# A change to a kernel

A Trainium2 kernel in raw Bass. Each change is traced through the code before it is run; then its result is given, and at the end why.

## The inputs

From the reference program:

~~~python
kernel_name = 'mk_decoder_preln_d2_seqx_r8_96b17c'
~~~

The reference program's inputs, by name, type and shape:

~~~text
x: float32 [4, 512, 128]
ctx_1024: float32 [4, 32, 128]
mask_1xSxS2_ff0: float32 [1, 512, 32]
mask_BxS2_bf0: bool [4, 32]
L0_attn_W_in: float32 [128, 4096]
L0_attn_b_in: float32 [4096]
L0_attn_W_out: float32 [1024, 128]
L0_attn_b_out: float32 [128]
L0_xattn_kernel_q: float32 [1, 1, 128, 128]
L0_xattn_kernel_k: float32 [1, 1, 128, 128]
L0_xattn_kernel_v: float32 [1, 1, 128, 128]
L0_xattn_bias_q: float32 [128]
L0_xattn_bias_k: float32 [128]
L0_xattn_bias_v: float32 [128]
L0_ffn_q_w: float32 [128, 128]
L0_ffn_q_b: float32 [128]
L0_ffn_k_w: float32 [128, 64]
L0_ffn_k_b: float32 [64]
L0_ffn_v_w: float32 [128, 64]
L0_ffn_v_b: float32 [64]
L0_ffn_o_w: float32 [128, 128]
L0_ffn_o_b: float32 [128]
L0_ffn_router_w: float32 [128, 8]
L0_ffn_router_b: float32 [8]
L0_ffn_w1: float32 [8, 128, 256]
L0_ffn_b1: float32 [8, 256]
L0_ffn_w2: float32 [8, 256, 128]
L0_ffn_b2: float32 [8, 128]
L1_attn_wq: float32 [128, 1024]
L1_attn_wk: float32 [128, 1024]
L1_attn_wv: float32 [128, 1024]
L1_attn_wo: float32 [1024, 128]
L1_attn_q_norm_w: float32 [1024]
L1_attn_k_norm_w: float32 [1024]
L1_xattn_Wq: float32 [128, 128]
L1_xattn_bq: float32 [128]
L1_xattn_Wkv: float32 [128, 256]
L1_xattn_bkv: float32 [256]
L1_xattn_Wout: float32 [128, 128]
L1_xattn_bout: float32 [128]
L1_ffn_w_gate: float32 [352, 128]
L1_ffn_w_up: float32 [352, 128]
L1_ffn_w_down: float32 [128, 352]
~~~

## The kernel

This version passes the check below. Parts that the changes do not touch are left out, as marked.

~~~python
from contextlib import ExitStack
import numpy as np
import concourse.bass as bass
from concourse import mybir
P = 128
B = 4
S = 512
QT = S // P
CK = 32
BANK = 512
BANKS = 8
H0, E0 = 16, 64
PAIRS = H0 // 2
UNITS = B * PAIRS
EPS0 = 1e-4
HC, KPH, HDC = 16, 4, 8
GROUPS = HC // 4
# ... lines 18 to 44 left out
    for name, which in (("q", q_part), ("k", k_part)):
# ... lines 46 to 66 left out
def constant_places():
    at, places = 0, {}
    for name, a in constant_columns().items():
        places[name] = (at, a.shape[1])
        at += a.shape[1]
    return places, at
def psum_jobs():
    jobs = [(("ln", 0, b), 1, [("xt_ready", b + 1)]) for b in range(B)]
    jobs += [(("tb", 0), 1, [("bias_cols", 1)])]
    def project_keys(u):
        return [(("K", u), 1, [("k_sb", 2 * u + 2)]), (("V", u), 1, [("v_sb", u + 1)])]
    def project_queries(u):
        return [(("QA", u), 1, [("mq_scaled", 2 * u + 1), ("mq_squared", 2 * u + 1)]),
                (("QB", u), 1, [("mq_scaled", 2 * u + 2), ("mq_squared", 2 * u + 2)]),
                (("G", u), 1, [("g_sb", u + 1)])]
    def key_norms(u):
        return [(("k2", u), 1, [("k2_sb", u + 1)])]
    def weighted_values(u):
        return [(("PV", u), 1, [("h_done", u + 1)]), (("RS", u), 1, [("rs_log", u + 1)])]
    jobs += project_keys(0) + project_queries(0) + key_norms(0)
    for u in range(UNITS):
        jobs += [(("S", u, c), 1, [("guarded", 8 * u + c + 1)]) for c in range(8)]
        if u + 1 < UNITS:
            jobs += project_keys(u + 1)
        if u >= 1:
            jobs += weighted_values(u - 1)
        if u + 1 < UNITS:
# ... lines 94 to 103 stand in the diff
    jobs += [(("ln", 2, b), 1, [("xt_ready", 2 * B + b + 1)]) for b in range(B)]
    jobs += stage_c_jobs()
    jobs += stage_d_jobs()
    jobs += stage_e_jobs()
    jobs += stage_f_jobs()
    return jobs
def stage_c_jobs():
    jobs = [(("tb", 2), 1, [("expand_cols", 1)])]
    def prepare(w):
        value = [(("cV", w // GROUPS), 1, [("c_v", w // GROUPS + 1)])] if w % GROUPS == 0 else []
        return value + [(("cQ", w), 1, [("c_high", 2 * w + 1)]), (("cK", w), 1, [("c_high", 2 * w + 2)])]
    def maxima(w, i):
        return [(("cS", w, i), 2, [("c_max", 8 * w + i + 1)])]
    def turned_max(w):
        return [(("cM", w), 1, [("c_qm", w + 1)])]
    def back(w):
        b, g = divmod(w, GROUPS)
        return [(("cA", w), 1, [("c_ao", w + 1)])] + (
            [(("cT", b), 1, [("c_aot", b + 1)]), (("cO", b), 1, [("c_mla", b + 1)])] if g == GROUPS - 1 else [])
    last = B * GROUPS - 1
    jobs += prepare(0)
    for i in range(8):
        jobs += maxima(0, i)
    jobs += prepare(1) + turned_max(0)
    for w in range(last + 1):
        for i in range(8):
            if w < last:
                jobs += maxima(w + 1, i)
            jobs += [(("cP", w, i), 2, [("c_exp", 8 * w + i + 1)])]
        if w + 2 <= last:
            jobs += prepare(w + 2)
        if w < last:
# ... lines 136 to 139 left out
    jobs += back(last)
# ... lines 141 to 145 left out
    for i in range(B * NE):
# ... lines 147 to 151 left out
        b, e = divmod(i, NE)
        if b and e == 3:
            jobs += [(("ln", 3, b - 1), 1, [("xt_ready", 3 * B + b)])]
# ... lines 155 to 160 left out
def stage_d_jobs():
    jobs = [(("ln", 3, B - 1), 1, [("xt_ready", 4 * B)])] + norm_jobs(B - 1)
    jobs += [(("yt", 0, m), 1, [("xqk", m + 1)]) for m in range(2)]
    steps = B * len(TILES1)
    def start(n):
        b, ti = divmod(n, len(TILES1))
# ... lines 167 to 173 left out
    def finish(n):
        out = [(("dY", n), 2, [("d_y", n + 1)])]
        b, ti = divmod(n, len(TILES1))
        return out + ([(("out1", b), 1, [("x_new", 3 * B + b + 1)])] if ti == len(TILES1) - 1 else [])
    jobs += start(0) + start(1)
    for n in range(steps):
# ... lines 180 to 183 left out
        if n >= 8 and (n - 3) % len(TILES1) == 0:
            jobs += [(("ln", 4, n // len(TILES1) - 1), 1, [("xt_ready", 4 * B + n // len(TILES1))])]
        jobs += [(("dT", n), 2, [("d_pt", n + 1)])]
    return jobs + finish(steps - 1)
def stage_e_jobs():
    jobs = [(("eK", 0), 1, [("e_k", 1)])]
    jobs += [(("eV", b), 1, [("e_v4", b + 1)]) for b in range(B)]
    jobs += [(("ln", 4, B - 1), 1, [("xt_ready", 5 * B)])]
# ... lines 192 to 203 left out
    for n in range(steps):
        b, t = divmod(n, QT)
# ... lines 206 to 216 left out
    jobs = []
# ... lines 218 to 245 left out
def decoder_kernel(nc, a, out, stop=6):
    places, n_consts = constant_places()
    placed = place_jobs(psum_jobs())
    with ExitStack() as ctx:
# ... lines 250 to 252 left out
        def sem(name):
            if name not in sems:
                sems[name] = ctx.enter_context(nc.semaphore(name))
            return sems[name]
# ... lines 257 to 261 left out
        def full(eng, key):
            k, _, value, _ = placed[key]
            eng.wait_ge(full_sem[k], value)
# ... lines 265 to 279 left out
        BGP = sb("BGP", [P, PAIRS])
# ... lines 281 to 291 left out
        Wout = sb("Wout", [P, PAIRS, P])
# ... lines 293 to 306 left out
        W2 = sb("W2", [P, NE, 2, P])
        B2 = sb("B2", [NE, P])
        QKROW = sb("QKROW", [1, 2 * GROUPS, P])
        BQK = sb("BQK", [P, 2 * GROUPS])
        ARENA = sb("ARENA", [P, 27900])
        def carve(at, shape, dt=F32):
            n = int(np.prod(shape))
            words = n if dt == F32 else n // 2
            t = ARENA[:, at:at + words]
            if dt != F32:
                t = t.bitcast(dt)
            if len(shape) > 1:
                names = "abcd"[:len(shape)]
                t = t.rearrange(f"p ({' '.join(names)}) -> p {' '.join(names)}",
                                **{c: s for c, s in zip(names, shape)})
            return t, at + words
        HT, at = carve(0, [2, PAIRS, S])
        D, at = carve(at, [2, 2, QT, S])
        MQ, at = carve(at, [2, S])
        SK, at = carve(at, [2, S])
        KSQ, at = carve(at, [S])
        VA, at = carve(at, [3, QT, P])
        GA, at = carve(at, [3, S])
        LR, at = carve(at, [S])
        RR, at = carve(at, [S])
        GR, at = carve(at, [S])
        K2, at = carve(at, [2, QT, 2])
# ... lines 334 to 340 stand in the diff
        xtmp, at2 = carve(at2, [P])
        LT, at2 = carve(at2, [B, S])
        WX, at = carve(0, [2, GROUPS, P])
        VC, at = carve(at, [2, QT, HC, 32])
        V32, at = carve(at, [2, S])
        HI, at = carve(at, [2, S], BF16)
        R1, at = carve(at, [2, S])
        MID, at = carve(at, [2, S], BF16)
        KST, at = carve(at, [S], BF16)
        QS, at = carve(at, [2, S], BF16)
        KM, at = carve(at, [2, 4, S], BF16)
        NMX, at = carve(at, [2, QT, 4])
        RMX, at = carve(at, [QT, 4])
        TMX, at = carve(at, [2, QT, P], BF16)
        AOS, at = carve(at, [2, S])
        RCP, at = carve(at, [QT, 4])
        AOTOK, at = carve(at, [2, QT, HC * KPH])
        AOT, at = carve(at, [S])
        PT_SLOTS = 12
        PT, end = carve(at, [PT_SLOTS, 2, S])
        CT, at = carve(at, [B, S])
        ACC, at = carve(at, [2, S])
        TMP, at = carve(at, [2, S])
        H1, at = carve(at, [2, 2, S])
        RT = []
        for _ in range(12):
            t, at = carve(at, [B * QT, NE])
# ... lines 368 to 431 left out
        for at2 in (0, at):
            scratch = []
            for shape in ([4, 2 * FI // BLK], [2 * FI], [2 * FI], [2 * FI]):
                t, at2 = carve(at2, shape)
                scratch.append(t)
            X_SCRATCH.append(scratch)
        at = at2
        YQ, at = carve(at, [2, QT, P])
        XQT, at = carve(at, [B, S])
        SG, at = carve(at, [2, 2, FI])
        HF, at = carve(at, [2, FI])
        HQ, at = carve(at, [2, 2, FI])
        HQT, at = carve(at, [2, 2, 3 * P])
        for name in ("d_weights_in", "bias_in", "e_weights_in", "gram_turned", "gram", "zy", "ss", "r_log", "r_rms", "ym",
                     "xqk", "d_q", "d_k", "d_biased", "d_v", "d_max", "d_exp", "d_norm", "d_pt", "d_y", "e_k", "e_v4",
                     "e_vx", "e_kx", "e_ctx4", "e_q", "e_biased", "e_shift", "e_max", "f_rounded", "f_added", "e_exp", "e_rc", "e_p", "e_pt", "e_o", "xb4",
                     "mask_bias", "f_weights_in", "f_wq", "f_w", "f_yq", "f_x", "f_silu", "f_h", "f_hq", "f_ht", "x_final"):
            sem(name)
        for name in ("expand_rows_in", "expand_cols", "expanded", "c_init", "c_v", "c_v32", "c_high", "c_less_high", "c_mid", "c_kst", "c_qs", "c_km", "c_max",
                     "c_tmx", "c_qm", "c_exp", "c_aos", "c_ao", "c_aot", "c_mla", "r_logits", "r_shift", "r_exp",
                     "r_comb", "r_ct", "h1_ready", "acc_set", "weighed", "summed", "cw_in", "row_set", "xy"):
            sem(name)
        for b in range(B):
            sem(f"x_in{b}")
        for name in ("bv_in", "cols_in", "win_first_in", "out_done", "consts_in", "win_in", "rows_in", "bcast_in", "xw_in", "identb_ready",
                     "bias_cols", "ln_stats", "ln_log", "ln_rstd", "ln_y", "xt_ready", "dve_chain",
                     "mq_scaled", "mq_squared", "k_sb", "ksq", "v_sb", "g_sb", "k2_sb", "guarded", "rooted",
                     "logged", "w_ready", "w_paired", "w_summed", "rs_log", "rs_inv", "gr", "h_done", "x_biased", "x_new",
# ... lines 460 to 465 stand in the diff
        def tensor_c(pe, begin, done, ln_turn):
            last = B * GROUPS - 1
            pe.wait_ge(sem("expand_rows_in"), 16 * 48)
            o = begin(("tb", 2))
            for i in range(2 * GROUPS):
                mm = pe.transpose(o[:, i:i + 1], QKROW[:, i, :], ident[0:1, 0:1])
            done(mm, ("tb", 2))
            def prepare(w):
                b, g = divmod(w, GROUPS)
                if g == 0:
                    pe.wait_ge(sem("xt_ready"), 2 * B + b + 1)
                    o = begin(("cV", b))
                    for kt in range(QT):
                        mm = pe.matmul(o[:, kt * 64:kt * 64 + 64], XT[:, b, kt * P:(kt + 1) * P], VW[:],
                                       start=True, stop=True)
                    done(mm, ("cV", b))
                for side, key in enumerate(("cQ", "cK")):
                    o = begin((key, w))
                    done(pe.matmul(o, WX[:, side, g, :], XT[:, b], start=True, stop=True), (key, w))
            def maxima(w, i):
                t, jp = divmod(i, 2)
                if i == 0:
                    pe.wait_ge(sem("c_qs"), w + 1)
                    pe.wait_ge(sem("c_km"), w + 1)
                o = begin(("cS", w, i))
                for j in range(2):
                    mm = pe.matmul(o[:, j, :], QS[:, w % 2, t * P:(t + 1) * P], KM[:, w % 2, 2 * jp + j, :],
                                   start=True, stop=True)
                done(mm, ("cS", w, i))
            def turned_max(w):
                pe.wait_ge(sem("c_tmx"), w + 1)
                o = begin(("cM", w)).bitcast(BF16)
                for t in range(QT):
                    mm = pe.transpose(o[:, t * P:(t + 1) * P], TMX[:, w % 2, t, :], identb[:])
                done(mm, ("cM", w))
            def shifted(w, i):
                kp, j = divmod(i, 4)
# ... lines 503 to 509 left out
                done(mm, ("cP", w, i))
            def values(w):
                b, g = divmod(w, GROUPS)
                pe.wait_ge(sem("c_v"), b + 1)
                o = begin(("cV4", w))
                for kt in range(QT):
                    for j in range(4):
                        n = 8 * w + 4 * (kt // 2) + j
                        pe.wait_ge(sem("c_exp"), n + 1)
                        mm = pe.matmul(o[32 * j:32 * j + 32, :], VC[:, b % 2, kt, 4 * g + j, :],
                                       PT[:, n % PT_SLOTS, kt % 2, :], start=kt == 0, stop=kt == QT - 1)
                done(mm, ("cV4", w))
            def back(w):
                b, g = divmod(w, GROUPS)
                pe.wait_ge(sem("c_aos"), w + 1)
                o = begin(("cA", w))
                for t in range(QT):
                    mm = pe.transpose(o[:, t * P:(t + 1) * P], AOS[:, w % 2, t * P:(t + 1) * P], ident)
                done(mm, ("cA", w))
                if g == GROUPS - 1:
                    pe.wait_ge(sem("c_ao"), w + 1)
                    o = begin(("cT", b))
                    for t in range(QT):
                        mm = pe.transpose(o[0:64, t * P:(t + 1) * P], AOTOK[:, b % 2, t, :], ident)
                    done(mm, ("cT", b))
                    pe.wait_ge(sem("c_aot"), b + 1)
                    o = begin(("cO", b))
# ... lines 537 to 543 stand in the diff
            prepare(1)
            turned_max(0)
            for w in range(last + 1):
                for i in range(8):
                    if w < last:
                        maxima(w + 1, i)
                    shifted(w, i)
                if w + 2 <= last:
                    prepare(w + 2)
                if w < last:
                    turned_max(w + 1)
                values(w)
                if w:
                    back(w - 1)
            back(last)
            o = begin(("rt", 0))
            for b in range(B):
                pe.wait_ge(sem("c_mla"), b + 1)
                for t in range(QT):
                    n = b * QT + t
                    mm = pe.matmul(o[:, n * NE:(n + 1) * NE], XT[:, b, t * P:(t + 1) * P], RW[:], start=True, stop=True)
            done(mm, ("rt", 0))
            pe.wait_ge(sem("d_weights_in"), 80)
            for i in range(4):
                m, half = divmod(i, 2)
                o = begin(("gt", i))
                for c in range(4):
# ... lines 571 to 585 left out
            def up(i):
                b, e = divmod(i, NE)
# ... lines 588 to 591 left out
            for i in range(B * NE):
                b, e = divmod(i, NE)
# ... lines 594 to 608 left out
                if early(i, 3) is not None:
                    ln_turn(3, early(i, 3))
                if early(i, 5) is not None:
# ... lines 612 to 621 left out
        def scalar_c(act, rstd, xt_out):
            last = B * GROUPS - 1
            def prepare(w):
                g = w % GROUPS
                for side, key in enumerate(("cQ", "cK")):
# ... lines 627 to 629 left out
                    c = side * GROUPS + g
# ... lines 631 to 642 left out
            def back(w):
                b, g = divmod(w, GROUPS)
                if g == GROUPS - 1:
                    full(act, ("cT", b))
                    act.copy(AOT[0:64, :], bank(("cT", b))[0:64, :]).then_inc(sem("c_aot"), 1)
# ... lines 648 to 653 left out
            for w in range(last + 1):
# ... lines 655 to 660 left out
                if w + 2 <= last:
# ... lines 662 to 665 left out
            back(last)
            act.wait_ge(sem("r_shift"), 1)
            act.activation(RT[1], RT[0], ACT.Exp).then_inc(sem("r_exp"), 1)
            for i in range(4):
                m, half = divmod(i, 2)
                full(act, ("gt", i))
                act.copy(WT[m][:, 4 * half:4 * half + 4, :].rearrange("p c d -> p (c d)"), bank(("gt", i))
                         ).then_inc(sem("gram_turned"), 1)
            for m in range(2):
                full(act, ("gg", m))
                act.copy(GM[:, m, :], bank(("gg", m))[:, 0:P]).then_inc(sem("gram"), 1)
            for b in range(B):
                full(act, ("rc", b))
                act.copy(CT[0:NE, b], bank(("rc", b))[0:NE, :]).then_inc(sem("r_ct"), 1)
            c0 = NCOL["L0_ffn_b1"]
            for i in range(B * NE):
                for c in range(2):
                    full(act, ("h1", i, c))
                    k = c0 + 2 * (i % NE) + c
                    act.activation(H1[:, i % 2, c], bank(("h1", i, c)), ACT.Gelu, bias=BN[:, k:k + 1]
                                   ).then_inc(sem("h1_ready"), 1)
                if early(i, 1) is not None:
                    act.preload_act_table_set("natural_log_exp_and_others")
                    rstd(3, early(i, 1))
                if early(i, 4) is not None:
                    xt_out(3, early(i, 4))
                if early(i, 7) is not None:
                    act.preload_act_table_set("natural_log_exp_and_others")
                    rms(act, early(i, 7))
            for i in range(2):
                full(act, ("fW", i))
                act.copy(WGU[:, i, :], bank(("fW", i))[:, 0:FI]).then_inc(sem("f_w"), 1)
# ... lines 698 to 709 stand in the diff
                                        KW.rearrange("p (h c) -> p h c", c=KPH))):
                dst = WX[:, side].rearrange("p g (j r) -> p (g j) r", r=32)[:, :, 0:6 * KPH]
# ... lines 712 to 717 stand in the diff
                b, g = divmod(w, GROUPS)
                if g == 0:
                    full(dve, ("cV", b))
                    for kt in range(QT):
                        ins = dve.tensor_tensor(VC[:, b % 2, kt, :, 0:KPH],
                                                bank(("cV", b))[:, kt * 64:kt * 64 + 64].rearrange("p (h c) -> p h c", c=KPH),
                                                BVC.rearrange("p (h c) -> p h c", c=KPH), ALU.add)
                    ins.then_inc(sem("c_v"), 1)
                for side, name in enumerate("qk"):
                    dve.wait_ge(sem("c_high"), 2 * w + side + 1)
                    dve.scalar_tensor_tensor(out=R1[:, side], in0=HI[:, side], scalar=const(name + "_less_high"),
                                             in1=V32[:, side], op0=ALU.mult, op1=ALU.add).then_inc(sem("c_less_high"), 1)
            def stacks(w):
                for side, name in enumerate("qk"):
                    dve.wait_ge(sem("c_mid"), 2 * w + side + 1)
                    dve.scalar_tensor_tensor(out=QS[:, w % 2] if side == 0 else KST, in0=MID[:, side],
                                             scalar=const(name + "_less_mid"), in1=R1[:, side], op0=ALU.mult,
                                             op1=ALU.add).then_inc(sem("c_qs" if side == 0 else "c_kst"), 1)
                dve.wait_ge(sem("c_kst"), w + 1)
                for j in range(4):
                    ins = dve.tensor_scalar(KM[:, w % 2, j], KST, const("head_rows")[:, j:j + 1], None, ALU.mult)
                ins.then_inc(sem("c_km"), 1)
            def maxima(w):
                for i in range(8):
                    t, jp = divmod(i, 2)
                    full(dve, ("cS", w, i))
                    dve.tensor_reduce(NMX[:, w % 2, t, 2 * jp:2 * jp + 2], bank(("cS", w, i)), AX.X, ALU.max,
                                      negate=True).then_inc(sem("c_max"), 1)
            def split_maxima(w):
                dve.wait_ge(sem("c_max"), 8 * w + 8)
                part = [TMX[:, w % 2].rearrange("p t (j r) -> p t j r", r=32)[:, :, :, 24 + k] for k in range(3)]
# ... lines 749 to 757 left out
            def back(w):
                b, g = divmod(w, GROUPS)
# ... lines 760 to 776 left out
            for w in range(last + 1):
                if w < last:
                    maxima(w + 1)
                    split_maxima(w + 1)
                if w + 2 <= last:
                    prepare(w + 2)
                if w < last:
                    add_maxima(w + 1)
                if w + 2 <= last:
# ... lines 786 to 788 left out
            back(last)
# ... lines 790 to 822 left out
            for i in range(B * NE):
                b, e = divmod(i, NE)
                if early(i, 0) is not None:
                    stats(3, early(i, 0))
                if early(i, 2) is not None:
                    normalize(3, early(i, 2))
                if early(i, 6) is not None:
# ... lines 830 to 870 left out
        def norms(pe, begin, done, b):
            pe.wait_ge(sem("xt_ready"), 3 * B + b + 1)
# ... lines 873 to 878 left out
        def tensor_d(pe, begin, done, ln_turn):
            ln_turn(3, B - 1)
# ... lines 881 to 888 left out
            def start(n):
                b, ti = divmod(n, len(TILES1))
# ... lines 891 to 911 left out
            def finish(n):
                b, ti = divmod(n, len(TILES1))
# ... lines 914 to 932 left out
            for n in range(STEPS1):
# ... lines 934 to 937 left out
                if turn_next(n) is not None:
                    ln_turn(4, turn_next(n))
# ... lines 940 to 952 left out
        def scalar_d(act, rstd, xt_out):
            act.preload_act_table_set("natural_log_exp_and_others")
            rstd(3, B - 1)
            xt_out(3, B - 1)
# ... lines 957 to 961 left out
            def start(n):
                b, ti = divmod(n, len(TILES1))
# ... lines 964 to 985 left out
            for n in range(STEPS1):
                if n:
                    turned(n - 1)
                if stats_next(n - 1) is not None:
                    rstd(4, stats_next(n - 1))
# ... lines 991 to 994 left out
                if turn_next(n) is not None:
                    xt_out(4, turn_next(n))
# ... lines 997 to 1006 left out
        def vector_d(dve, link, stats, normalize, add_to_stream):
            stats(3, B - 1)
            normalize(3, B - 1)
# ... lines 1010 to 1019 left out
            def start(n):
                b, ti = divmod(n, len(TILES1))
# ... lines 1022 to 1044 left out
            def finish(n):
                b, ti = divmod(n, len(TILES1))
# ... lines 1047 to 1061 left out
            for n in range(STEPS1):
                weights(n)
                if stats_next(n - 2) is not None:
                    normalize(4, stats_next(n - 2))
# ... lines 1066 to 1069 left out
                if stats_next(n) is not None:
                    stats(4, stats_next(n))
# ... lines 1072 to 1074 left out
        def tensor_e(pe, begin, done, ln_turn):
# ... lines 1076 to 1082 left out
            ln_turn(4, B - 1)
            for b in range(B):
                pe.wait_ge(sem("xt_ready"), 4 * B + b + 1)
# ... lines 1086 to 1093 left out
            def scores(n):
                b, t = divmod(n, QT)
# ... lines 1096 to 1115 left out
            for n in range(STEPS):
                b, t = divmod(n, QT)
# ... lines 1118 to 1134 left out
        def scalar_e(act, rstd, xt_out):
# ... lines 1136 to 1140 left out
            rstd(4, B - 1)
            xt_out(4, B - 1)
# ... lines 1143 to 1146 left out
            def turned(n):
                b, t = divmod(n, QT)
# ... lines 1149 to 1154 left out
            for n in range(STEPS + 3):
                b, t = divmod(n, QT)
                if t == 1 and b >= 2:
                    rstd(5, b - 2)
# ... lines 1159 to 1174 left out
        def vector_e(dve, link, stats, normalize, add_to_stream):
# ... lines 1176 to 1193 left out
            stats(4, B - 1)
            normalize(4, B - 1)
            dve.wait_ge(sem("mask_bias"), 1)
            def shift(n):
                b, t = divmod(n, QT)
# ... lines 1199 to 1214 left out
            for n in range(STEPS + 2):
                b, t = divmod(n, QT)
# ... lines 1217 to 1220 left out
                if b >= 2 and t == 0:
# ... lines 1222 to 1224 left out
                    stats(5, b - 2)
                if b >= 2 and t == 1:
                    normalize(5, b - 2)
# ... lines 1228 to 1231 left out
            stats(5, B - 1)
        def quantize_y(dve, link, b, last=0):
# ... lines 1234 to 1238 left out
            quantize(dve, link, X_SCRATCH[1], P, Y[:, b].rearrange("p t d -> p (t d)"), S, YQ[:, b % 2].rearrange("p t d -> p (t d)"), "f_yq", last)
# ... lines 1240 to 1267 left out
        def quantize(dve, link, scratch, rows, src, n, dst, name, last=0):
# ... lines 1269 to 1274 left out
            A, M, T = (t[r, 0:n] for t in scratch[1:4])
            link(dve.tensor_reduce(amax, v, AX.X, ALU.max, apply_absolute_value=True))
            if last:
                dve.wait_ge(sem("f_hq"), last)
# ... lines 1279 to 1284 left out
            added = dve.tensor_tensor(T, A, M, ALU.add)
            if dst is None:
                added.then_inc(sem(name), 1)
                return
            link(added)
# ... lines 1290 to 1293 left out
        def tensor_f(pe, begin, done):
            pe.wait_ge(sem("f_w"), 3)
            def start(n):
                b, t = divmod(2 * n, QT)
# ... lines 1298 to 1330 left out
        def scalar_f(act, rstd):
            rstd(5, B - 1)
# ... lines 1333 to 1350 left out
        def vector_f(dve, link, normalize):
            def add(n):
                b, t = divmod(2 * n, QT)
# ... lines 1354 to 1356 left out
            for n in range(STEPSF):
# ... lines 1358 to 1367 left out
                if n == 0:
                    normalize(5, B - 1)
# ... lines 1370 to 1374 left out
        def _(sp):
# ... lines 1376 to 1411 left out
            for t in range(6):
                for side, src in enumerate((a["L0_ffn_q_b"].rearrange("(o g j c) -> o g j c", o=1, g=GROUPS, j=4)[:, :, :, 0:KPH],
                                            a["L0_ffn_k_b"].rearrange("(o g j c) -> o g j c", o=1, g=GROUPS, j=4))):
                    for g in range(GROUPS):
                        dst = QKROW[:, side * GROUPS + g, :].rearrange("o (j r) -> o j r", j=4)[:, :, t * KPH:(t + 1) * KPH]
                        sp.dma_start(dst, src[:, g]).then_inc(sem("expand_rows_in"), 16)
            if stop > 3:
                sp.wait_ge(sem("g_sb"), UNITS)
# ... lines 1420 to 1424 left out
                sp.wait_ge(sem("h_done"), UNITS)
# ... lines 1426 to 1451 left out
        def _(pe):
# ... lines 1453 to 1465 left out
            def ln_turn(k, b):
                pe.wait_ge(sem("ln_y"), k * B + b + 1)
                transposes(("ln", k, b), Y[:, b])
            def wpair(p, kind):
                return WKVG[:, kind, 2 * p:2 * p + 2, :].rearrange("p h e -> p (h e)")
            def project_keys(u):
                b, p = divmod(u, PAIRS)
# ... lines 1473 to 1479 left out
            def project_queries(u):
                b, p = divmod(u, PAIRS)
# ... lines 1482 to 1494 left out
            def scores(u):
# ... lines 1496 to 1498 left out
                for c in range(8):
                    hd, kt = divmod(c, QT)
# ... lines 1501 to 1518 left out
            def project_out(b):
                pe.wait_ge(sem("h_done"), (b + 1) * PAIRS)
                o = begin(("out0", b))
                for t in range(QT):
                    for p in range(PAIRS):
                        mm = pe.matmul(o[:, t * P:(t + 1) * P], HT[:, b % 2, p, t * P:(t + 1) * P], Wout[:, p, :],
                                       start=p == 0, stop=p == PAIRS - 1)
                done(mm, ("out0", b))
            pe.wait_ge(sem("consts_in"), 16)
            for b in range(B):
                ln_turn(0, b)
            pe.wait_ge(sem("rows_in"), 16 * 2)
            o = begin(("tb", 0))
            done(pe.transpose(o[:, 0:64], BROW[:], ident[0:64, 0:64]), ("tb", 0))
            pe.wait_ge(sem("win_first_in"), 16 * 5)
            pe.wait_ge(sem("xt_ready"), 1)
            project_keys(0)
            project_queries(0)
            key_norms(0)
            for u in range(UNITS):
                scores(u)
                if u == 0:
                    pe.wait_ge(sem("win_in"), 16 * 5)
                if u + 1 < UNITS:
                    project_keys(u + 1)
                if u >= 1:
                    weighted_values(u - 1)
                if u + 1 < UNITS:
                    project_queries(u + 1)
                    key_norms(u + 1)
                if u == 2:
# ... lines 1550 to 1555 stand in the diff
            o = begin(("tb", 1))
            done(pe.transpose(o[:, 0:N_COLS], NROW[0:N_COLS, :], ident[0:N_COLS, 0:N_COLS]), ("tb", 1))
            pe.wait_ge(sem("xw_in"), LOADS_XW)
            transposes(("xmask", 0), MSK)
            o = begin(("ctxT", 0))
            done(pe.transpose(o[:, 0:P], CTX[:], ident), ("ctxT", 0))
            pe.wait_ge(sem("ctxT_sb"), 1)
            o = begin(("xk", 0))
# ... lines 1564 to 1571 stand in the diff
                done(pe.matmul(o, XK[:, 0, :], XT[:, b], start=True, stop=True), ("xq", b))
            pe.wait_ge(sem("xk_sb"), 1)
            for b in range(B):
                pe.wait_ge(sem("xq_sb"), b + 1)
                o = begin(("xs", b))
                done(pe.matmul(o[b * CK:(b + 1) * CK, :], xkT[:, b * CK:(b + 1) * CK], xqT[:, b],
                               start=True, stop=True), ("xs", b))
            pe.wait_ge(sem("xv_sb"), 1)
            for b in range(B):
                pe.wait_ge(sem("logits"), b + 1)
                o = begin(("xo", b))
                r = slice(b * CK, (b + 1) * CK)
                for t in range(QT):
                    mm = pe.matmul(o[:, t * P:(t + 1) * P], LT[r, b, t * P:(t + 1) * P], xv[r, :],
                                   start=True, stop=True)
                done(mm, ("xo", b))
            if stop > 2:
                for b in range(B):
                    ln_turn(2, b)
                tensor_c(pe, begin, done, ln_turn)
            if stop > 3:
                tensor_d(pe, begin, done, ln_turn)
            if stop > 4:
                tensor_e(pe, begin, done, ln_turn)
            if stop > 5:
                tensor_f(pe, begin, done)
        @block.scalar
        def _(act):
            def rstd(k, b, eps="eps_ln"):
                act.wait_ge(sem("ln_stats"), k * B + b + 1)
                act.activation(RSTD[:, b, 0], MV[:, b, :, 1], ACT.Ln, bias=const(eps)).then_inc(sem("ln_log"), 1)
                act.wait_ge(sem("ln_log"), k * B + b + 1)
                act.activation(RSTD[:, b, 1], RSTD[:, b, 0], ACT.Exp, scale=-0.5).then_inc(sem("ln_rstd"), 1)
            def xt_out(k, b):
                full(act, ("ln", k, b))
                act.copy(XT[:, b], bank(("ln", k, b))).then_inc(sem("xt_ready"), 1)
            def squares(u):
                p = u % PAIRS
# ... lines 1610 to 1616 left out
                act.wait_ge(sem("guarded"), 8 * u + 4 * hd + 4)
                d = D[:, u % 2, hd].rearrange("p k q -> p (k q)")
                act.activation(d, d, ACT.Sqrt).then_inc(sem("rooted"), 1)
            def weights(u):
                act.preload_act_table_set("natural_log_exp_and_others")
                for hd in range(2):
                    d = D[:, u % 2, hd].rearrange("p k q -> p (k q)")
                    act.wait_ge(sem("rooted"), 2 * u + hd + 1)
                    act.activation(d, d, ACT.Ln, bias=const("eps_w")).then_inc(sem("logged"), 1)
                    if hd == 0 and u >= 1:
                        row_sums(u - 1)
                    if hd == 0 and u + 1 < UNITS:
                        squares(u + 1)
                for hd in range(2):
                    d = D[:, u % 2, hd].rearrange("p k q -> p (k q)")
                    act.wait_ge(sem("logged"), 2 * u + hd + 1)
                    act.activation(d, d, ACT.Exp, scale=-2.0).then_inc(sem("w_ready"), 1)
            def row_sums(u):
                full(act, ("RS", u))
                if u >= 1:
                    act.wait_ge(sem("rs_inv"), u)
                act.activation(LR, bank(("RS", u)), ACT.Ln, bias=const("eps_w")).then_inc(sem("rs_log"), 1)
                act.wait_ge(sem("rs_log"), u + 1)
                if u >= 1:
                    act.wait_ge(sem("gr"), u)
                act.activation(RR, LR, ACT.Exp, scale=-1.0).then_inc(sem("rs_inv"), 1)
            act.wait_ge(sem("consts_in"), 16)
            act.preload_act_table_set("natural_log_exp_and_others")
            for b in range(B):
                rstd(0, b)
            for b in range(B):
                xt_out(0, b)
            act.wait_ge(sem("bias_cols"), 1)
            squares(0)
            for u in range(UNITS):
# ... lines 1652 to 1657 stand in the diff
            act.copy(MT, bank(("xmask", 0))).then_inc(sem("mask_sb"), 1)
            full(act, ("ctxT", 0))
            act.copy(CTXT[:], bank(("ctxT", 0))[:, 0:P]).then_inc(sem("ctxT_sb"), 1)
            full(act, ("xk", 0))
# ... lines 1662 to 1671 stand in the diff
                act.activation(xqT[:, b], bank(("xq", b)), ACT.Relu, bias=BN[:, c:c + 1]).then_inc(sem("xq_sb"), 1)
            for b in range(B):
                full(act, ("xs", b))
                r = slice(b * CK, (b + 1) * CK)
                act.activation(LT[r, b], bank(("xs", b))[r, :], ACT.Relu,
                               scale=float(1 / np.sqrt(P))).then_inc(sem("xs_relu"), 1)
            if stop > 2:
                for b in range(B):
                    rstd(2, b)
                for b in range(B):
                    xt_out(2, b)
                scalar_c(act, rstd, xt_out)
            if stop > 3:
                scalar_d(act, rstd, xt_out)
            if stop > 4:
                scalar_e(act, rstd, xt_out)
            if stop > 5:
                scalar_f(act, rstd)
        @block.vector
        def _(dve):
            steps = [0]
            def link(ins):
                steps[0] += 1
                ins.then_inc(sem("dve_chain"), 1)
                dve.wait_ge(sem("dve_chain"), steps[0])
            def stats(k, b):
                if k:
                    dve.wait_ge(sem("x_new"), (k - 1) * B + b + 1)
                else:
                    dve.wait_ge(sem(f"x_in{b}"), 16)
                for t in range(QT):
                    ins = dve.bn_stats(STAT[:, b, t, :], X[:, b, t, :])
                link(ins)
                for t in range(QT):
                    ins = dve.bn_aggr(MV[:, b, t, :], STAT[:, b, t, :])
                ins.then_inc(sem("ln_stats"), 1)
            def normalize(k, b):
                dve.wait_ge(sem("ln_rstd"), k * B + b + 1)
                dve.wait_ge(sem("ln_stats"), k * B + b + 1)
                for t in range(QT):
                    ins = dve.tensor_scalar(Y[:, b, t, :], X[:, b, t, :], MV[:, b, t, 0:1],
                                            RSTD[:, b, 1, t:t + 1], ALU.subtract, ALU.mult)
                ins.then_inc(sem("ln_y"), 1)
            def layernorm(k):
                for b in range(B):
                    stats(k, b)
                    if b:
                        normalize(k, b - 1)
                normalize(k, B - 1)
            def evacuate_keys(u):
                p = u % PAIRS
# ... lines 1723 to 1736 left out
            def evacuate_queries(u):
                p = u % PAIRS
# ... lines 1739 to 1744 left out
            def evacuate_gates(u):
                p = u % PAIRS
# ... lines 1747 to 1755 left out
            def guard(u, c):
                hd, kt = divmod(c, QT)
# ... lines 1758 to 1760 left out
                dve.tensor_scalar(D[:, u % 2, hd, kt, :], bank(("S", u, c)), K2[:, u % 2, kt, hd:hd + 1], 1e-30,
                                  ALU.add, ALU.max).then_inc(sem("guarded"), 1)
            def gated(u):
                full(dve, ("PV", u))
                dve.wait_ge(sem("gr"), u + 1)
                b, p = divmod(u, PAIRS)
                dve.tensor_tensor(HT[:, b % 2, p, :], bank(("PV", u)), GR, ALU.mult).then_inc(sem("h_done"), 1)
# ... lines 1768 to 1771 left out
            layernorm(0)
# ... lines 1773 to 1779 left out
                r = slice(hd * 64, hd * 64 + 64)
                dve.tensor_copy(BGP[r, :], kinds[r, hd, 3, :])
            dve.memset(SK[64:128, 0, :], 1.0)
            dve.memset(SK[0:64, 1, :], 1.0)
            dve.wait_ge(sem("bias_cols"), 1)
            dve.wait_ge(sem("bv_in"), 16)
            evacuate_keys(0)
            evacuate_queries(0)
            evacuate_gates(0)
            key_norms(0)
            for u in range(UNITS):
                for c in range(4):
                    if c == 0 and u >= 2:
                        full(dve, ("RS", u - 2))
                    guard(u, c)
                for c in range(4, 8):
                    guard(u, c)
                if u + 1 < UNITS:
                    evacuate_keys(u + 1)
                    evacuate_queries(u + 1)
                if u >= 1:
                    gated(u - 1)
                if u + 1 < UNITS:
                    evacuate_gates(u + 1)
                    key_norms(u + 1)
                if u >= 2 and (u - 2) % PAIRS == PAIRS - 1:
                    b = (u - 2) // PAIRS
# ... lines 1807 to 1817 stand in the diff
            dve.tensor_scalar(xv, xtmp, 0.0, None, ALU.max).then_inc(sem("xv_sb"), 1)
            dve.wait_ge(sem("mask_sb"), 1)
            for b in range(B):
                r = slice(b * CK, (b + 1) * CK)
                dve.wait_ge(sem("xs_relu"), b + 1)
                dve.tensor_tensor(LT[r, b], LT[r, b], MT[r, :], ALU.add).then_inc(sem("logits"), 1)
            for b in range(B):
                full(dve, ("xo", b))
# ... lines 1826 to 1833 stand in the diff
            if stop > 4:
                vector_e(dve, link, stats, normalize, add_to_stream)
            if stop > 5:
                vector_f(dve, link, normalize)
        @block.gpsimd
        def _(pool):
            pool.memset(QKROW[:], 0.0).then_inc(sem("row_set"), 1)
            pool.wait_ge(sem("row_set"), 1)
            pool.memset(QKROW[:, GROUPS:].rearrange("o g (j r) -> o (g j) r", r=32)[:, :, 24:27], 1.0
                        ).then_inc(sem("row_set"), 1)
            def sum_weights(u):
                for hd in range(2):
                    n = 2 * u + hd
                    pool.wait_ge(sem("w_ready"), n + 1)
                    if n:
                        pool.wait_ge(sem("w_summed"), n)
                    pool.tensor_tensor(WPAIR, D[:, u % 2, hd, 0:2], D[:, u % 2, hd, 2:4], ALU.add
                                       ).then_inc(sem("w_paired"), 1)
                    pool.wait_ge(sem("w_paired"), n + 1)
                    if u >= 2:
                        full(pool, ("RS", u - 2))
                    pool.tensor_tensor(WSUM[:, u % 2, hd], WPAIR[:, 0], WPAIR[:, 1], ALU.add).then_inc(sem("w_summed"), 1)
            def scale_gates(u):
                pool.wait_ge(sem("rs_inv"), u + 1)
                pool.wait_ge(sem("g_sb"), u + 1)
                if u >= 1:
                    pool.wait_ge(sem("h_done"), u)
                pool.tensor_tensor(GR, GA[:, u % 3, :], RR, ALU.mult).then_inc(sem("gr"), 1)
            pool.wait_ge(sem("bcast_in"), 32)
            for b in range(B):
                pool.wait_ge(sem("ln_y"), b + 1)
                pool.tensor_tensor(X[:, b], X[:, b], Bout[:].unsqueeze(1).to_broadcast([P, QT, P]),
                                   ALU.add).then_inc(sem("x_biased"), 1)
            pool.wait_ge(sem("x_biased"), B)
            for u in range(UNITS):
                if u >= 1:
# ... lines 1870 to 1875 stand in the diff
                pool_e(pool)
def kernel(**inputs):
    import numpy as _np
    import concourse.bacc as _bacc
    from concourse import mybir as _mybir
    from concourse.bass_utils import run_bass_kernel_spmd as _run
    nc = _bacc.Bacc("TRN2", target_bir_lowering=False, num_devices=1)
    given = dict(inputs)
    given["consts"] = _np.concatenate([c.astype(_np.float32) for c in constant_columns().values()], axis=1)
    given["window_bias"] = window_bias()
    arrays, aps = {}, {}
    for name, value in given.items():
        v = _np.ascontiguousarray(value)
        arrays[f"in_{name}_dram"] = v
        aps[name] = nc.dram_tensor(f"in_{name}_dram", v.shape, _mybir.dt.from_np(v.dtype), kind="ExternalInput").ap()
    result = nc.dram_tensor("out_0_dram", (B, S, P), _mybir.dt.float32, kind="ExternalOutput").ap()
    decoder_kernel(nc, aps, result)
    r = _run(nc, [arrays], core_ids=[0])
    return r.results[0]["out_0_dram"]
~~~

## The check

Each version is built for the chip and then run in the instruction-level simulator with its race detector on. The run must end, and the outputs must be finite and agree with the reference within bounds. A version can fail by a data race, a semaphore race, a deadlock, NaN or inf, wrong values, a read of memory that it has not written, or a refusal by the build. The simulator fills memory that was never written with NaN and refuses most reads of bytes that still belong to an earlier tile.

## Change 1, to the kernel above

~~~diff
--- before.py
+++ after.py
@@ -94,10 +94,13 @@
             jobs += project_queries(u + 1) + key_norms(u + 1)
         if u >= 2 and (u - 2) % PAIRS == PAIRS - 1:
             jobs += [(("out0", (u - 2) // PAIRS), 1, [("x_new", (u - 2) // PAIRS + 1)])]
+        b, p = divmod(u - 3, PAIRS)
+        if p == 0 and 1 <= b < B:
+            jobs += [(("ln", 1, b - 1), 1, [("xt_ready", B + b)])]
     jobs += weighted_values(UNITS - 1) + [(("out0", B - 1), 1, [("x_new", B)])]
     jobs += [(("tb", 1), 1, [("bias_cols", 2)]), (("xmask", 0), 1, [("mask_sb", 1)]), (("ctxT", 0), 1, [("ctxT_sb", 1)]),
              (("xk", 0), 1, [("xk_sb", 1)]), (("xv", 0), 1, [("xv_sum", 1)])]
-    jobs += [(("ln", 1, b), 1, [("xt_ready", B + b + 1)]) for b in range(B)]
+    jobs += [(("ln", 1, B - 1), 1, [("xt_ready", 2 * B)])]
     jobs += [(("xq", b), 1, [("xq_sb", b + 1)]) for b in range(B)]
     jobs += [(("xs", b), 1, [("xs_relu", b + 1)]) for b in range(B)]
     jobs += [(("xo", b), 1, [("x_new", B + b + 1)]) for b in range(B)]
@@ -334,7 +337,7 @@
         WPAIR, at = carve(at, [2, S])
         WSUM, at = carve(at, [2, 2, S])
         MSK = sb("MSK", [P, QT, P])
-        MT, at2 = carve(0, [S])
+        MT, at2 = carve(21400, [S])
         xqT, at2 = carve(at2, [B, S])
         xkT, at2 = carve(at2, [P])
         xv, at2 = carve(at2, [P])
@@ -460,6 +463,9 @@
                      "mask_sb", "ctxT_sb", "xk_sb", "xv_sum", "xv_sb", "xq_sb", "xs_relu", "logits"):
             sem(name)
         block = ctx.enter_context(nc.Block())
+        def added(u, units_after):
+            b, p = divmod(u - units_after - 1, PAIRS)
+            return b - 1 if p == 0 and 1 <= b < B else None
         def early(i, steps_after):
             b, e = divmod(i - steps_after, NE)
             return b - 1 if e == 0 and 1 <= b < B else None
@@ -537,7 +543,6 @@
                     done(pe.matmul(o, OW[:], AOT, start=True, stop=True), ("cO", b))
             pe.wait_ge(sem("cw_in"), 160)
             pe.wait_ge(sem("expanded"), 2)
-            pe.wait_ge(sem("c_init"), 3)
             prepare(0)
             for i in range(8):
                 maxima(0, i)
@@ -698,12 +703,7 @@
             full(act, ("fW", 2))
             act.copy(WD[:, 0:2, :].rearrange("p c d -> p (c d)"), bank(("fW", 2))[:, 0:2 * P])
             act.copy(WD[0:96, 2, :], bank(("fW", 2))[0:96, 2 * P:3 * P]).then_inc(sem("f_w"), 1)
-        def vector_c(dve, link, stats, normalize):
-            last = B * GROUPS - 1
-            dve.memset(WX, 0.0).then_inc(sem("c_init"), 1)
-            dve.memset(VC, 0.0).then_inc(sem("c_init"), 1)
-            dve.memset(AOT, 0.0).then_inc(sem("c_init"), 1)
-            dve.memset(TMX, 0.0).then_inc(sem("c_init"), 1)
+        def expand_weights(dve, link):
             dve.wait_ge(sem("c_init"), 4)
             dve.wait_ge(sem("cw_in"), 160)
             for side, src in enumerate((QW.rearrange("p (h c) -> p h c", c=HDC)[:, :, 0:KPH],
@@ -712,6 +712,8 @@
                 dve.tensor_copy(dst.rearrange("p h (t c) -> p h t c", c=KPH),
                                 src.unsqueeze(2).to_broadcast([P, HC, 6, KPH])).then_inc(sem("expanded"), 1)
             link(dve.memset(VC.rearrange("p b k h e -> p (b k h) e")[:, :, KPH], 1.0))
+        def vector_c(dve, link, stats, normalize):
+            last = B * GROUPS - 1
             full(dve, ("tb", 2))
             dve.tensor_copy(BQK[:], bank(("tb", 2))[:, 0:2 * GROUPS]).then_inc(sem("expand_cols"), 1)
             def prepare(w):
@@ -1550,6 +1552,8 @@
                     pe.wait_ge(sem("bcast_in"), 32)
                 if u >= 2 and (u - 2) % PAIRS == PAIRS - 1:
                     project_out((u - 2) // PAIRS)
+                if added(u, 2) is not None:
+                    ln_turn(1, added(u, 2))
             weighted_values(UNITS - 1)
             project_out(B - 1)
             pe.wait_ge(sem("cols_in"), 16 * len(NCOL))
@@ -1564,8 +1568,7 @@
             done(pe.matmul(o[:, 0:P], XK[:, 1, :], CTXT[:], start=True, stop=True), ("xk", 0))
             o = begin(("xv", 0))
             done(pe.matmul(o[:, 0:P], CTXT[:], XK[:, 2, :], start=True, stop=True), ("xv", 0))
-            for b in range(B):
-                ln_turn(1, b)
+            ln_turn(1, B - 1)
             for b in range(B):
                 pe.wait_ge(sem("xt_ready"), B + b + 1)
                 o = begin(("xq", b))
@@ -1652,6 +1655,10 @@
                 root(u, 0)
                 root(u, 1)
                 weights(u)
+                if added(u, 1) is not None:
+                    rstd(1, added(u, 1))
+                if added(u, 2) is not None:
+                    xt_out(1, added(u, 2))
             row_sums(UNITS - 1)
             full(act, ("xmask", 0))
             act.wait_ge(sem("h_done"), UNITS)
@@ -1662,10 +1669,8 @@
             act.wait_ge(sem("bias_cols"), 2)
             c = NCOL["L0_xattn_bias_k"]
             act.activation(xkT, bank(("xk", 0))[:, 0:P], ACT.Relu, bias=BN[:, c:c + 1]).then_inc(sem("xk_sb"), 1)
-            for b in range(B):
-                rstd(1, b)
-            for b in range(B):
-                xt_out(1, b)
+            rstd(1, B - 1)
+            xt_out(1, B - 1)
             c = NCOL["L0_xattn_bias_q"]
             for b in range(B):
                 full(act, ("xq", b))
@@ -1807,11 +1812,16 @@
                     if b == 0:
                         dve.wait_ge(sem("x_biased"), B)
                     add_to_stream(0, b, ("out0", b))
+                    stats(1, b)
+                if added(u, 1) is not None:
+                    normalize(1, added(u, 1))
             gated(UNITS - 1)
             add_to_stream(0, B - 1, ("out0", B - 1))
             full(dve, ("tb", 1))
             dve.tensor_copy(BN[:, 0:N_COLS], bank(("tb", 1))[:, 0:N_COLS]).then_inc(sem("bias_cols"), 1)
-            layernorm(1)
+            stats(1, B - 1)
+            normalize(1, B - 1)
+            expand_weights(dve, link)
             full(dve, ("xv", 0))
             dve.tensor_tensor(xtmp, bank(("xv", 0))[:, 0:P], BXV[:], ALU.add).then_inc(sem("xv_sum"), 1)
             dve.wait_ge(sem("xv_sum"), 1)
@@ -1826,8 +1836,10 @@
                 dve.scalar_tensor_tensor(out=X[:, b], in0=bank(("xo", b)).rearrange("p (t d) -> p t d", t=QT),
                                          scalar=0.0, in1=X[:, b], op0=ALU.max, op1=ALU.add
                                          ).then_inc(sem("x_new"), 1)
+                stats(2, b)
             if stop > 2:
-                layernorm(2)
+                for b in range(B):
+                    normalize(2, b)
                 vector_c(dve, link, stats, normalize)
             if stop > 3:
                 vector_d(dve, link, stats, normalize, add_to_stream)
@@ -1870,6 +1882,9 @@
                     scale_gates(u - 1)
                 sum_weights(u)
             scale_gates(UNITS - 1)
+            pool.wait_ge(sem("h_done"), UNITS)
+            for t in (WX, VC, AOT, TMX):
+                pool.memset(t, 0.0).then_inc(sem("c_init"), 1)
             if stop > 2:
                 pool_c(pool)
             if stop > 4:
~~~

### Trace

1. The hunks, in order.
   - `psum_jobs`: jobs `("ln", 1, b-1)` for b-1 = 0..2 go inside the unit loop; only `("ln", 1, B-1)` stays after it.
   - Carving: the group `MT, xqT, xkT, xv, xtmp, LT` moves from ARENA word 0 to 21400.
   - `added(u, units_after)` is new.
   - `tensor_c`: the wait on `c_init` 3 goes.
   - `vector_c`: four DVE memsets go (`WX`, `VC`, `AOT`, `TMX`). The expansion becomes `expand_weights`, still waiting `c_init` 4 and `cw_in` 160.
   - PE, ACT and DVE: layernorm 1 for batches 0..2 moves into the unit loop; batch 3 stays after it. `expand_weights` runs before the `xv` add. `stats(2, b)` follows each `xo` addition.
   - Pool: after `scale_gates(UNITS - 1)` it waits `h_done` 32 and memsets `WX, VC, AOT, TMX`, each incrementing `c_init`.

2. ARENA words in the attention stage, with PAIRS = 8, S = 512, QT = 4:
   - HT 0..8192, D 8192..16384, MQ to 17408, SK to 18432, KSQ to 18944.
   - VA to 20480, GA to 22016, LR to 22528, RR to 23040, GR to 23552, K2 to 23568.
   - WPAIR to 24592, WSUM to 26640.

   The moved group: MT 21400..21912, xqT to 23960, xkT to 24088, xv to 24216, xtmp to 24344, LT to 26392. ARENA holds 27900, so it fits.

3. Does the moved group hit live attention data? MT lies on GA, xqT on GA, LR, RR, GR, K2 and WPAIR, and LT on WPAIR and WSUM. ACT writes MT after `act.wait_ge(sem("h_done"), UNITS)`. `gated(31)` waits `gr` 32, Pool's `gr` follows `rs_inv` 32, and that follows the full RS bank of unit 31. Hence the GA, GR and WSUM readers are done. K2's reads in `guard` precede `gated` in the DVE FIFO. DVE writes xtmp and xv after its own `gr` 32 wait. Those lines order it.

4. Does stage C hit the moved group? PT is at 13632..25920 and overlaps it. PT is written from the `cP` banks, whose matmuls come after the `xo` matmuls that read LT and xv. The Trainium skill's tensor engine page states that matmuls start and complete in program order, so a full `cP` bank implies those reads ended. The activation lines for PT are left out; the printed `cP` job release `c_exp` fits this.

5. Early layernorm order: `added(u, 1)` is 0 at u = 10, 1 at 18, 2 at 26; `added(u, 2)` fires at 11, 19, 27. The job list tests `divmod(u - 3, PAIRS)`, so p = 0 with b = 1 also at u = 11, placed after the `out0` slot, matching PE. At u = 9 DVE adds `out0` of batch 0 and runs `stats(1, 0)`, which waits `x_new` 1.

6. Can u = 10 deadlock? DVE's `normalize(1, 0)` waits `ln_rstd` 5, which ACT gives after `weights(10)`. That needs `guarded` of unit 10 (earlier in DVE's iteration), the RS bank of unit 9 and the query banks of unit 11. PE supplies those once DVE has evacuated the banks, which precedes `normalize`. PE then needs `ln_y` 5 only at u = 11, and ACT copies the turned bank at the end of u = 11. No cycle shows. XT[:, 0] is overwritten at u = 11, and the units of batch 0 ended at u = 7. The last case, u = 27, writes batch 2, last used by unit 23.

7. The `c_init` count: four Pool increments meet the wait for 4. PE's removed wait for 3 is covered for WX by `expanded` 2, which DVE gives after `c_init` 4. `stats(2, b)` waits `x_new` B + b + 1, raised by the addition just before. Where SP issues the `cw_in` loads is left out, so nothing is decided there.

8. What do the Pool memsets overwrite? `WX, at = carve(0, [2, GROUPS, P])` with GROUPS = 4 is 1024 words, 0..1024. `VC, at = carve(at, [2, QT, HC, 32])` is 2*4*16*32 = 4096 words, 1024..5120. TMX is 11056..11568 and AOT 13120..13632, both inside D.

9. Are D's readers finished? The PV matmuls of unit 31 fill the bank that `gated(31)` reads before `h_done` 32; Pool's own reads of D are bound by `w_summed`, which PE's RS matmuls of unit 31 need. D is closed.

10. Are HT's readers finished? `project_out(b)` reads `HT[:, b % 2, p, ...]`. Batch 2 uses half 0, words 0..4096, and PE runs it at u = 25, before the PV matmuls of unit 31. By PE's in-order completion, `h_done` 32 covers it, so the WX memset is safe.

11. Batch 3 uses half 1, words 4096..8192. `project_out(B - 1)` starts with `pe.wait_ge(sem("h_done"), (b + 1) * PAIRS)`, that is 32. Pool's line is `pool.wait_ge(sem("h_done"), UNITS)`, also 32. The same increment releases both. VC reaches word 5120, so words 4096..5120 are pairs 0 and 1 of that half, read by PE for every t from 0 to 3.

12. Does another wait hold Pool back? Between `scale_gates(UNITS - 1)` and the memsets, the diff prints only the `h_done` wait; nothing waits `x_new` 4 or the `out0` bank of batch 3. The removed DVE memsets came after `add_to_stream(0, B - 1, ...)` and thus after that bank was full, an order Pool does not inherit. The WX memset ahead of VC adds only delay.

13. Weighing: the Pool write of VC and PE's read of `HT[:, 1, 0:2]` share 1024 words per partition with no semaphore path between them, on every schedule. Should the memset land first, the zeros would also spoil batch 3's projection, but the unordered pair comes first. The forecast is that the race detector reports a data race on these ARENA words.

Verdict before the run: it fails with a data race (chance of passing: 4 in 100).

### Result

The version failed with a data race.

~~~text
RaceCondition: Single-core race (core 0)
READ(ARENA) without proper synchronization with prior op WRITE(ARENA) which is Pool instruction #173, but this READ is only synchronized with Pool instructions through #171.
Prior Instruction I-12309 :  PL Memset out=[dt.float32@ARENA_set+1024:[[27900, 128], [1, 4096]]] mode=Const constant=0  update:S[c_init]++1
Current Instruction I-2088 :  PE Matmult wait:S[guarded]>=253 out=[dt.float32@PS_set+1536:[[4096, 128], [1, 128]]] in=[dt.float32@Wout_set:[[1024, 128], [1, 128]], dt.float32@ARENA_set+4096:[[27900, 128], [1, 128]]] start_tensor_calc=True stop_tensor_calc=False tile_size=(128, 128) tile_position=(0, 0) 
~~~

## Trying a fix

Steps 11 and 12 found it. Pool #173, the `VC` memset from word 1024 over 4096 words, meets PE's I-2088 reading word 4096 against `Wout`, in `project_out(B - 1)`. Pool needs proof that this projection ended; `x_new` at B supplies it through DVE's addition.

~~~diff
--- before.py
+++ after.py
@@ -1884,4 +1884,5 @@
             scale_gates(UNITS - 1)
             pool.wait_ge(sem("h_done"), UNITS)
+            pool.wait_ge(sem("x_new"), B)
             for t in (WX, VC, AOT, TMX):
                 pool.memset(t, 0.0).then_inc(sem("c_init"), 1)
~~~

`x_new` 4 follows the full `out0` bank of batch 3, hence every matmul of that projection. DVE reaches it before `expand_weights` waits `c_init` 4, so no cycle forms. Later `x_new` increments follow that wait on DVE. The counts and the space stay as they were. What remains is a hidden fault in left-out lines, such as the `cw_in` loads now awaited earlier or the body of `pool_c`; neither looks likely. Chance of passing: 88 in 100.

The patched version passed the check.

The run confirms the added wait in the simulator; the patched version was not run on a chip. It cures the fault, since the clears now follow batch 3's projection. They also wait for DVE's addition, an overlap that a wait on the `out0` bank alone would keep. The older `h_done` wait is now implied. The body of `add_to_stream` is left out; the printed `out0` job, released by `x_new`, bears out the order.

## Why change 1 failed

The rule comes from the code and the Trainium skill's overview: engines run in parallel, and only semaphores order their accesses to shared memory. A count that lets a reader start says nothing of its end. Before the change the memsets stood in DVE's `vector_c`, behind `full(dve, ("xo", b))`, whose matmuls follow the projection in PE's program order. A chip is exposed too: zeros may replace gated values before PE reads them. Not run on a chip.

The trace in hindsight. The forecast was right. Step 11 decided it, with steps 8 and 12 giving the overlap of 1024 words and the missing wait; these hold. Step 4 rested on left-out lines for the writes of `PT`, and step 7 left the issue of `cw_in` open. The patched version keeps the moved group at word 21400, the early layernorm and the four-increment `c_init`, so its pass bears out steps 3 to 7 for the check, not for the chip.

To carry over. When writes to reused memory move to another engine or earlier in the program, list every last reader of the old contents and check that the new wait follows its completion, not merely the event that lets that reader start.
